# Setup phase reordered: query and output weight preparation and the last eight value projections moved in among the key projections

A Trainium2 kernel in raw Bass, reviewed for correctness before it was run.

## The reference

~~~python
import numpy as np
import jax
import jax.numpy as jnp
def _softmax(x, axis=-1):
    return jax.nn.softmax(x, axis=axis)
def _gelu(x):
    return jax.nn.gelu(x, approximate=True)
def _silu(x):
    return jax.nn.silu(x)
def _sigmoid(x):
    return jax.nn.sigmoid(x)
def _layernorm(x, axis=-1, eps=1e-05):
    m = jnp.mean(x, axis=axis, keepdims=True)
    v = jnp.var(x, axis=axis, keepdims=True)
    return (x - m) / jnp.sqrt(v + eps)
def _scatter_add(tgt, idx, src, axis=0):
    return tgt.at[idx].add(src)
def _segment_sum(src, seg, n):
    return jax.ops.segment_sum(src, seg, n)
kernel_name = 'mk_xattn_seq_d1_seqx_r2_ee4a18'
def setup_inputs(seed: int=0):
    np.random.seed(seed)
    _w = jnp.asarray
    def _rec_inputs():
        import jax
        import jax.numpy as jnp
        _rk = jax.random.key(seed)
        x = 7.22e-05 + 1 * jax.random.normal(jax.random.fold_in(_rk, 1), (32, 512, 512), jnp.float32)
        _lenS = 512 - jax.random.randint(jax.random.fold_in(_rk, 7), (32,), 0, max(1, 512 // 4) + 1, jnp.int32)
        _lenS2 = 77 - jax.random.randint(jax.random.fold_in(_rk, 8), (32,), 0, max(1, 77 // 4) + 1, jnp.int32)
        _ctx_1024P = jax.random.normal(jax.random.fold_in(_rk, 11), (32, 16, 512), jnp.float32)
        _ctx_1024c = jax.random.dirichlet(jax.random.fold_in(_rk, 511), 0.3 * jnp.ones((16,), jnp.float32), (32, 77))
        _ctx_1024t = jnp.einsum('bsk,bkd->bsd', _ctx_1024c, _ctx_1024P)
        _ctx_1024t = _ctx_1024t * jax.lax.rsqrt(jnp.mean(jnp.square(_ctx_1024t)) + 1e-12) * 0.953939
        ctx_1024 = 4.13588e-05 + 0.999923 * (_ctx_1024t + 0.3 * jax.random.normal(jax.random.fold_in(_rk, 611), (32, 77, 512), jnp.float32))
        return (x, ctx_1024)
    x, ctx_1024 = _rec_inputs()
    def _L0_xattn_setup():
        import jax, jax.numpy as jnp
        import numpy as np
        EPS = 1e-06
        ROPE_BASE = 10000.0
        def rmsnorm(x, w):
            return x * jax.lax.rsqrt(jnp.mean(x * x, axis=-1, keepdims=True) + EPS) * w
        def rope(t, offset, head_dim):
            T = t.shape[1]
            half = head_dim // 2
            inv_freq = 1.0 / ROPE_BASE ** (jnp.arange(0, half, dtype=jnp.float32) / half)
            pos = jnp.arange(T, dtype=jnp.float32) + offset
            ang = pos[:, None] * inv_freq[None, :]
            cos = jnp.concatenate([jnp.cos(ang), jnp.cos(ang)], axis=-1)[None, :, None, :]
            sin = jnp.concatenate([jnp.sin(ang), jnp.sin(ang)], axis=-1)[None, :, None, :]
            t1, t2 = (t[..., :half], t[..., half:])
            rot = jnp.concatenate([-t2, t1], axis=-1)
            return t * cos + rot * sin
        key = jax.random.key(seed)
        ks = jax.random.split(key, 6)
        B, Td, Te, d = (4, 1024, 1024, 512)
        s = 1.0 / np.sqrt(d)
        return {'x': jax.random.normal(ks[0], (B, Td, d), jnp.float32), 'encoder_out': jax.random.normal(ks[1], (B, Te, d), jnp.float32), 'norm_w': jnp.ones((d,), jnp.float32), 'Wq': jax.random.normal(ks[2], (d, d), jnp.float32) * s, 'Wkv': jax.random.normal(ks[3], (2 * d, d), jnp.float32) * s, 'Wo': jax.random.normal(ks[4], (d, d), jnp.float32) * s, 'decoder_offset': 0}
    _L0_xattn_all = _L0_xattn_setup()
    _L0_xattn_in = {k: v for k, v in _L0_xattn_all.items() if k in ('norm_w', 'Wq', 'Wkv', 'Wo')}
    del _L0_xattn_all
    return {'x': x, 'ctx_1024': ctx_1024, 'L0_xattn_norm_w': _L0_xattn_in['norm_w'], 'L0_xattn_Wq': _L0_xattn_in['Wq'], 'L0_xattn_Wkv': _L0_xattn_in['Wkv'], 'L0_xattn_Wo': _L0_xattn_in['Wo']}
def reference(x, ctx_1024, L0_xattn_norm_w, L0_xattn_Wq, L0_xattn_Wkv, L0_xattn_Wo):
    import jax
    import jax.numpy as jnp
    def _L0_xattn_ref(x, encoder_out, norm_w, Wq, Wkv, Wo, decoder_offset):
        import jax, jax.numpy as jnp
        import numpy as np
        EPS = 1e-06
        ROPE_BASE = 10000.0
        def rmsnorm(x, w):
            return x * jax.lax.rsqrt(jnp.mean(x * x, axis=-1, keepdims=True) + EPS) * w
        def rope(t, offset, head_dim):
            T = t.shape[1]
            half = head_dim // 2
            inv_freq = 1.0 / ROPE_BASE ** (jnp.arange(0, half, dtype=jnp.float32) / half)
            pos = jnp.arange(T, dtype=jnp.float32) + offset
            ang = pos[:, None] * inv_freq[None, :]
            cos = jnp.concatenate([jnp.cos(ang), jnp.cos(ang)], axis=-1)[None, :, None, :]
            sin = jnp.concatenate([jnp.sin(ang), jnp.sin(ang)], axis=-1)[None, :, None, :]
            t1, t2 = (t[..., :half], t[..., half:])
            rot = jnp.concatenate([-t2, t1], axis=-1)
            return t * cos + rot * sin
        B, Td, d = x.shape
        Te = encoder_out.shape[1]
        H = 16
        D = d // H
        residual = x
        h = rmsnorm(x, norm_w)
        q = (h @ Wq.T).reshape(B, Td, H, D)
        kv = (encoder_out @ Wkv.T).reshape(B, Te, 2, H, D)
        k, v = (kv[:, :, 0], kv[:, :, 1])
        q = rope(q, decoder_offset, D)
        k = rope(k, 0, D)
        scale = 1.0 / np.sqrt(D)
        scores = jnp.einsum('bqhd,bkhd->bhqk', q, k) * scale
        attn = jax.nn.softmax(scores, axis=-1)
        out = jnp.einsum('bhqk,bkhd->bqhd', attn, v).reshape(B, Td, d)
        out = out @ Wo.T
        return residual + out
    x = _L0_xattn_ref(x, ctx_1024, L0_xattn_norm_w, L0_xattn_Wq, L0_xattn_Wkv, L0_xattn_Wo, 0)
    return x
_drawn_inputs = setup_inputs
def setup_inputs(seed=0):
    import zlib
    import numpy as np
    out = dict(_drawn_inputs(seed))
    spreads = {'L0_xattn_norm_w': (1.0, 0.2)}
    factors = {}
    for name, (base, spread) in spreads.items():
        noise = np.random.default_rng([zlib.crc32(name.encode()), seed]).standard_normal(out[name].shape)
        drawn = base * np.exp(spread * noise) if base else spread * noise
        out[name] = jnp.asarray(drawn.astype(out[name].dtype))
    for name, factor in factors.items():
        out[name] = (out[name] * factor).astype(out[name].dtype)
    return out
~~~

## The kernel before

This version passed the check below.

Parts that the change does not touch are left out, as marked.

~~~python
from contextlib import ExitStack
import concourse.bass as bass
from concourse import mybir
F32 = mybir.dt.float32
F16 = mybir.dt.float16
ALU = mybir.AluOpType
ACT = mybir.ActivationFunctionType
AX = mybir.AxisListType
ABSMAX = bass.bass_isa.ReduceOp.absmax
P = 128
B, T, D = 32, 512, 512
S = 77
H, HD = 16, 32
KT = D // P
TT = T // P
G = H * HD // P
J = P // HD
UNITS = B * G
NTOK = B * S
CT = (NTOK + P - 1) // P
KCHUNK = (T // S) * S
EPS = 1e-6
TINY = 1e-30
W_TOP = 64.0
H_GAIN = 64.0
Q_TOP = 0.125
Q_GAIN = Q_TOP / (W_TOP * H_GAIN)
K_TOP = 8.0
O_TOP = 256.0
STACK = 3 * HD + 2
FIRST, LAST = -3, B + 2
LOOP_FROM, LOOP_TO = 4, B - 4
LO_V = 1
SWAP = [(d + HD // 2) % HD for d in range(HD)]
C_ID, C_COSQ, C_SINQ = 0, P, P + T
C_COSK, C_SINK = P + 2 * T, P + 2 * T + S
C_END = P + 2 * T + 2 * S
def shape_constants():
# ... lines 39 to 43 left out
    feature = np.arange(P) % HD
    sign = np.where(feature < half, -1.0, 1.0).astype(np.float32)[:, None]
    column = np.arange(T)
    q_pos = (TT * (column % P) + column // P).astype(np.float32)
    q_ang = freq.astype(np.float32)[feature % half][:, None] * q_pos[None, :]
    k_ang = freq.astype(np.float32)[feature % half][:, None] * np.arange(S, dtype=np.float32)[None, :]
    c[:, C_COSQ:C_COSQ + T] = np.cos(q_ang) * np.float32(Q_GAIN)
    c[:, C_SINQ:C_SINQ + T] = np.sin(q_ang) * sign * np.float32(Q_GAIN)
    c[:, C_COSK:C_COSK + S] = np.cos(k_ang)
    c[:, C_SINK:C_SINK + S] = np.sin(k_ang) * sign
    return c
def wait_from_first(eng, sem, value):
    if not isinstance(value, int) or value > 0:
        eng.wait_ge(sem, value)
class Slot:
    def __init__(self, pair, parity, g, steady):
# ... lines 60 to 71 left out
class Input:
    def __init__(self, nc, ctx, x, ident):
        sb = lambda name, shape, dt=F32: ctx.enter_context(nc.sbuf_tensor(name, shape, dt))
        sem = lambda name: ctx.enter_context(nc.semaphore(name))
# ... lines 76 to 110 left out
                                     ALU.pow).then_inc(self.rstd_b, 1)
    def normalise(self, act, t):
        b, half, par, j = t.unit(-8)
        act.wait_ge(self.rstd_b, t.s + 9)
        if j == 0:
            wait_from_first(act, self.turned, 4 * (b - 2) + 4)
        self.nc.scalar.activation(self.x_norm[:, par, j, :], self.x_in[:, par, j, :], ACT.Copy,
                                  scale=self.rstd[:, j:j + 1]).then_inc(self.normed, 1)
    def turn(self, pe, t, bank):
        b, half, par = t.batch(1)
        for j in range(TT):
            mm = self.nc.tensor.transpose(bank[:, j * P:(j + 1) * P],
                                          self.x_norm[:, par, j, t.g * P:(t.g + 1) * P], self.ident)
        mm.then_inc(self.turned, 1)
    def high(self, act, t, bank):
        b, half, par = t.batch(1)
        act.wait_ge(self.turned, t.s + 5)
        self.nc.scalar.activation(self.h_t[:, par, 0, t.g, :], bank[:, :], ACT.Copy).then_inc(self.h_hi, 1)
    def low(self, dve, t, bank):
        b, half, par = t.batch(1)
        dve.wait_ge(self.h_hi, t.s + 5)
        self.nc.vector.tensor_tensor(self.h_t[:, par, 1, t.g, :], bank[:, :], self.h_t[:, par, 0, t.g, :],
                                     ALU.subtract).then_inc(self.h_lo, 1)
def setup_block(nc, sb_keep, inp, x_ctx, norm_w, w_q, w_kv, w_o, consts_in, k_hi_dram, k_lo_dram, v_dram):
    consts, wq, wo, scales = sb_keep
    ident = consts[:, C_ID:C_ID + P]
    V, K, Q, O = range(4)
    mats = [w_kv[D:2 * D, :], w_kv[0:D, :], w_q, w_o]
    chunks = [(c, min(KCHUNK, NTOK - c)) for c in range(0, NTOK, KCHUNK)]
    k_items = [(q, m) for q in range(len(chunks)) for m in range(G)]
    NK = len(k_items)
    fill = [Slot(i // 2, i % 2, g, False) for i in range(FIRST, 0) for g in range(G)]
    CRING = 6
    BANKS, DIAGS = 3, 4
    def tokens(t):
        return min(P, NTOK - t * P)
    order = [("square", 0), ("norm", 0), ("gain", V), ("turn", "c", 0, 0), ("square", 1), ("norm", 1), ("turn", "c", 1, 0)]
    order += [("turn", "w", V, k) for k in range(KT)] + [("square", 2), ("gain", K)]
    beside = {t: [("turn", "w", K, t)] for t in range(KT)}
    for n in range(2 * KT):
        beside.setdefault(1 + n, []).append(("w_square", *divmod(n, KT)))
    beside.setdefault(CT - 7, []).append(("gain", Q))
    for k in range(KT):
        beside.setdefault(CT - 6 + k, []).append(("turn", "w", Q, k))
    beside.setdefault(CT - 4, []).append(("gain", O))
    for k in range(KT):
        beside.setdefault(CT - 2 + k // 2, []).append(("turn", "w", O, k))
    for q, (c, cols) in enumerate(chunks):
        beside.setdefault(min((c + cols + P - 1) // P, CT - 1), []).append(("table", q))
    for t in range(CT):
        if t + 3 < CT:
            order.append(("square", t + 3))
        if t + 2 < CT:
            order.append(("norm", t + 2))
        order.append(("value", t))
        if t + 2 < CT:
            order.append(("turn", "c", t + 2, 0))
        order.append(("spread", t))
        order += beside.get(t, [])
    order.append(("scales",))
    for n in range(NK):
        order.append(("key", n))
        order += [("fill", fill[f]) for f in range(n * len(fill) // (NK - G), (n + 1) * len(fill) // (NK - G)) if f < len(fill)]
    turns = [step for step in order if step[0] == "turn"]
    number = {step: z for z, step in enumerate(turns)}
    with ExitStack() as ctx:
        sb = lambda name, shape, dt=F32: ctx.enter_context(nc.sbuf_tensor(name, shape, dt))
        sem = lambda name: ctx.enter_context(nc.semaphore(name))
        ps = lambda name, shape: ctx.enter_context(nc.psum_tensor(name, shape, F32))
        w_nat = sb("w_nat", [P, 2, KT, D])
        kv_t = sb("kv_t", [P, 2, 2, KT, D], F16)
        w_col = sb("w_col", [P, KT])
        q_col = sb("q_col", [P, KT])
        c_nat = sb("c_nat", [P, CRING, D])
        c_norm = sb("c_norm", [P, 2, D])
        c_t = sb("c_t", [P, 2, KT, NTOK], F16)
        c_mean = sb("c_mean", [P, CT])
        c_floor = sb("c_floor", [P, CT])
        c_scale = sb("c_scale", [P, CT])
        c_size = sb("c_size", [P, CT])
        c_diag = sb("c_diag", [P, DIAGS, P])
        n_row = sb("n_row", [P, NTOK])
        n_sin = sb("n_sin", [P, NTOK])
        v_row = sb("v_row", [P, 2, D])
        swapped = sb("k_swapped", [P, 2, KCHUNK])
        cos_part = sb("k_cos_part", [P, 2, KCHUNK])
        sin_part = sb("k_sin_part", [P, 2, KCHUNK])
        k_rot = sb("k_rot", [P, 2, KCHUNK])
        k_part = sb("k_part", [P, 2, 2, KCHUNK], F16)
        s_junk = sb("s_junk", [P, D], F16)
        w_square = sb("w_square", [P, 2 * KT])
        ones = sb("ones", [P, P])
        tiny = sb("tiny", [P, 1])
        halves = sb("halves", [P, 2])
        tops = sb("tops", [P, 8])
        top_all = sb("top_all", [P, 8])
        w_top = sb("w_top", [P, 4])
        inv = sb("inv", [P, 4])
        gain = sb("gain", [P, 4])
        bound2 = sb("bound2", [P, 2])
        root = sb("root", [P, 2])
        bound = sb("bound", [P, 2])
        bound_inv = sb("bound_inv", [P, 2])
        k_gain = sb("k_gain", [P, 1])
        product = sb("product", [P, 2])
        tp = ps("tp", [P, BANKS, D])
        hp = ps("hp", [P, T])
# ... lines 218 to 236 left out
        hi_done = sem("hi_done")
        lo_done = sem("lo_done")
        v_done = sem("v_done")
        v_copied = sem("v_copied")
# ... lines 241 to 243 left out
        rooted = sem("rooted")
        scaled = sem("scaled")
        step_done = sem("step_done")
        sined, tabled = sem("sined"), sem("tabled")
# ... lines 248 to 258 left out
            eng.wait_ge(k_read, n + 1)
            eng.wait_ge(k_sin, n + 1)
            if n >= 2:
                eng.wait_ge(k_lo, n - 1)
            if n >= 1:
                eng.wait_ge(k_full, n)
            do.tensor_tensor(k_rot[:, n % 2, 0:size(n)], cos_part[:, n % 2, 0:size(n)],
                             sin_part[:, n % 2, 0:size(n)], ALU.add).then_inc(k_full, 1)
        @block.sync
        def _(sp):
            def load_w(m):
                if m >= 2:
                    sp.wait_ge(turned, number["turn", "w", m - 2, KT - 1] + 1)
                    sp.wait_ge(w_squared, 2 * KT)
                    sp.wait_ge(gained, m - 1)
                sp.dma_start(w_nat[:, m % 2, :, :], mats[m].rearrange("(t p) d -> p t d", p=P)).then_inc(w_in[m % 2], 16)
            def load_c(t):
                n = tokens(t)
                if t >= CRING:
                    sp.wait_ge(c_normed, t - CRING + 1)
                sp.dma_start(c_nat[0:n, t % CRING, :], x_ctx[t * P:t * P + n, :]).then_inc(c_in[t % CRING], 16)
            load_c(0)
            sp.dma_start(consts[:, C_ID:C_ID + P], consts_in[:, C_ID:C_ID + P]).then_inc(ident_in, 16)
            load_w(V)
            for t in range(1, 4):
                load_c(t)
            load_w(K)
            sp.dma_start(w_col[:, :], norm_w.rearrange("(k p) -> p k", p=P), allow_slow_non_contiguous=True).then_inc(col_in, 16)
            for t in range(4, CT):
                load_c(t)
                if t == CRING:
                    sp.dma_start(consts[:, P:C_END], consts_in[:, P:C_END]).then_inc(const_in, 16)
                if t in (CT - 6, CT - 3):
                    load_w({CT - 6: Q, CT - 3: O}[t])
            for b in range(2):
                sp.dma_start(inp.x_in[:, b, :, :], inp.x_load[b]).then_inc(inp.x_got[b], 16)
            def store_keys(n):
                q, m = k_items[n]
                c, cols = chunks[q]
                rows = slice(m * P, (m + 1) * P)
                sp.wait_ge(k_hi, n + 1)
                sp.dma_start(k_hi_dram[rows, c:c + cols], k_part[:, n % 2, 0, 0:cols]).then_inc(k_out[n % 2], 16)
                sp.wait_ge(k_lo, n + 1)
                sp.dma_start(k_lo_dram[rows, c:c + cols], k_part[:, n % 2, 1, 0:cols]).then_inc(k_out[n % 2], 16)
            for step in order:
                if step[0] == "key" and step[1] >= 2:
                    store_keys(step[1] - 2)
                elif step[0] == "fill" and step[1].i == -1 and step[1].g == 0:
                    sp.wait_ge(inp.normed, TT)
                    sp.dma_start(inp.x_in[:, 0, :, :], inp.x_load[2]).then_inc(inp.x_got[0], 16)
            store_keys(NK - 2)
            store_keys(NK - 1)
            for n in range(2):
                sp.wait_ge(k_out[n], 32 * ((NK + 1 - n) // 2))
                sp.wait_ge(v_out[n], 16 * ((CT + 1 - n) // 2))
        @block.tensor
        def _(pe):
            pe.wait_ge(ident_in, 16)
            pe.wait_ge(set_ready, 6)
            for step in order:
                if step[0] == "turn":
                    z = number[step]
                    if z >= BANKS:
                        pe.wait_ge(lo_done, z - BANKS + 1)
                    _, what, m, k = step
                    if what == "w":
                        pe.wait_ge(w_in[m % 2], 16 * (m // 2 + 1))
                        for t in range(KT):
                            mm = nc.tensor.transpose(tp[:, z % BANKS, t * P:(t + 1) * P],
                                                     w_nat[:, m % 2, t, k * P:(k + 1) * P], ident)
                    else:
                        t, n = m, tokens(m)
                        pe.wait_ge(c_normed, t + 1)
                        for k in range(KT):
                            mm = nc.tensor.transpose(tp[:, z % BANKS, k * P:k * P + n],
                                                     c_norm[0:n, t % 2, k * P:(k + 1) * P], ident[0:n, 0:n])
                    mm.then_inc(turned, 1)
                elif step[0] == "spread":
                    t, n = step[1], tokens(step[1])
                    pe.wait_ge(c_diagonal, t + 1)
                    wait_from_first(pe, n_copied, t)
                    nc.tensor.matmul(hp[:, 0:n], ones[0:n, :], c_diag[0:n, t % DIAGS, 0:n],
                                     start=True, stop=True).then_inc(n_spread, 1)
                elif step[0] == "value":
                    t, rows = step[1], tokens(step[1])
                    last = max(number["turn", "c", t, 0], number["turn", "w", V, KT - 1])
                    pe.wait_ge(lo_done, last + 1)
                    if t >= 2:
                        pe.wait_ge(v_copied, t - 1)
                    for k in range(KT):
                        for h, w in ((0, 0), (0, 1), (1, 0)):
                            mm = nc.tensor.matmul(vp[0:rows, t % 2, :], c_t[:, h, k, t * P:t * P + rows],
                                                  kv_t[:, V, w, k, :], start=(k == 0 and h == 0 and w == 0),
                                                  stop=(k == KT - 1 and h == 1))
                    mm.then_inc(v_done, 1)
                elif step[0] == "key":
                    n = step[1]
                    q, m = k_items[n]
                    c, cols = chunks[q]
                    if n == 0:
                        pe.wait_ge(lo_done, len(turns))
                    if n >= 2:
                        pe.wait_ge(k_read, n - 1)
                    for k in range(KT):
                        for w, h in ((0, 0), (0, 1), (1, 0)):
                            mm = nc.tensor.matmul(kp[:, n % 2, 0:cols], kv_t[:, K, w, k, m * P:(m + 1) * P],
                                                  c_t[:, h, k, c:c + cols], start=(k == 0 and h == 0 and w == 0),
                                                  stop=(k == KT - 1 and w == 1))
                    mm.then_inc(k_done, 1)
                elif step[0] == "fill" and step[1].batch_ok(1):
                    t = step[1]
                    if t.g == 0:
                        pe.wait_ge(inp.normed, TT)
                        pe.wait_ge(n_copied, CT)
                    wait_from_first(pe, inp.h_lo, t.s + 4)
                    inp.turn(pe, t, hp)
        def item(step):
            z = number[step]
            _, what, m, k = step
            src = tp[:, z % BANKS, :]
            if what == "c":
                n = tokens(m)
                src = src.rearrange("p (k n) -> p k n", k=KT)[:, :, 0:n]
                return src, [c_t[:, part, :, m * P:m * P + n] for part in range(2)], None
            dst = [(kv_t[:, m, part, k, :] if m in (V, K) else (wq, wo)[m - Q][:, part, k, :]) for part in range(2)]
            return src, dst, (q_col[:, k:k + 1] if m == Q else gain[:, m:m + 1])
        @block.scalar
        def _(act):
            taken = []
            def square(sem, rows, src, dst, scale):
                if taken:
                    act.wait_ge(taken[-1], taken.count(taken[-1]))
                nc.scalar.activation(s_junk[0:rows, :], src, ACT.Square, scale=scale, accum_out=dst).then_inc(sem, 1)
                taken.append(sem)
            def key_high(n):
                act.wait_ge(scaled, 1)
                act.wait_ge(k_full, n + 1)
                if n >= 2:
                    act.wait_ge(k_out[n % 2], 32 * (n // 2))
                nc.scalar.activation(k_part[:, n % 2, 0, 0:size(n)], k_rot[:, n % 2, 0:size(n)], ACT.Copy,
                                     scale=k_gain[:, :]).then_inc(k_hi, 1)
            act.wait_ge(set_ready, 6)
            for step in order:
                if step[0] == "square":
                    t, n = step[1], tokens(step[1])
                    act.wait_ge(c_in[t % CRING], 16 * (t // CRING + 1))
                    square(c_squared, n, c_nat[0:n, t % CRING, :], c_mean[0:n, t:t + 1], D ** -0.5 / H_GAIN)
                elif step[0] == "turn":
                    src, dst, scale = item(step)
                    act.wait_ge(turned, number[step] + 1)
                    if step[1] == "w":
                        act.wait_ge(gained, step[2] + 1)
                    nc.scalar.activation(dst[0], src, ACT.Copy, scale=1.0 if scale is None else scale).then_inc(hi_done, 1)
                elif step[0] == "w_square":
                    _, m, t = step
                    act.wait_ge(w_in[m % 2], 16)
                    square(w_squared, P, w_nat[:, m, t, :], w_square[:, m * KT + t:m * KT + t + 1], D ** -0.5)
                elif step[0] == "spread":
                    t, n = step[1], tokens(step[1])
                    act.wait_ge(n_spread, t + 1)
                    nc.scalar.activation(n_row[:, t * P:t * P + n], hp[:, 0:n], ACT.Copy).then_inc(n_copied, 1)
                elif step[0] == "value":
                    t, rows = step[1], tokens(step[1])
                    act.wait_ge(v_done, t + 1)
# ... lines 423 to 428 left out
                    act.dma_start(v_dram[t * P:t * P + rows, :], v_row[0:rows, t % 2, :]).then_inc(v_out[t % 2], 16)
                elif step[0] == "key" and step[1] >= 1:
                    key_high(step[1] - 1)
                elif step[0] == "fill":
                    t = step[1]
                    if t.has(-9):
# ... lines 435 to 437 left out
                    if t.has(-8):
                        inp.normalise(act, t)
            key_high(NK - 1)
        @block.gpsimd
        def _(pool):
# ... lines 443 to 445 left out
            nc.gpsimd.memset(halves[:, :], 0.5).then_inc(set_ready, 1)
            nc.gpsimd.memset(c_floor[:, CT - 1:CT], 0.0).then_inc(set_ready, 1)
            pool.wait_ge(set_ready, 6)
            reduced = 0
            for step in order:
                if step[0] == "square":
                    t, n = step[1], tokens(step[1])
# ... lines 453 to 456 left out
                    nc.gpsimd.tensor_tensor(c_scale[0:n, t:t + 1], c_floor[0:n, t:t + 1], inp.minus_half[0:n, :],
                                            ALU.pow).then_inc(c_rooted, 1)
                elif step[0] == "gain":
                    m = step[1]
                    pool.wait_ge(top_in, m + 1 + (m >= Q))
                    if m == Q:
                        nc.gpsimd.partition_all_reduce(top_all[:, 4:5], tops[:, 4:5], P, ABSMAX).then_inc(top_out, 1)
                    nc.gpsimd.partition_all_reduce(top_all[:, m:m + 1], tops[:, m:m + 1], P, ABSMAX).then_inc(top_out, 1)
                elif step[0] == "scales":
                    pool.wait_ge(row_top_in, 3)
                    nc.gpsimd.partition_all_reduce(top_all[:, 5:8], tops[:, 5:8], P, ABSMAX).then_inc(row_top_out, 1)
                    pool.wait_ge(bounded2, 1)
                    nc.gpsimd.tensor_tensor(root[:, :], bound2[:, :], halves[:, :], ALU.pow).then_inc(rooted, 1)
                elif step[0] == "key":
                    n = step[1]
                    q, m = k_items[n]
# ... lines 473 to 477 left out
                    nc.gpsimd.tensor_tensor(sin_part[:, n % 2, 0:size(n)], swapped[:, n % 2, 0:size(n)],
                                            n_sin[:, c:c + cols], ALU.mult).then_inc(k_sin, 1)
                    if n % 3 < 2:
                        key_sum(pool, nc.gpsimd, n)
                elif step[0] == "fill" and step[1].has(-9):
                    inp.root(pool, step[1])
        @block.vector
        def _(dve):
# ... lines 486 to 490 left out
            def key_low(n):
                dve.wait_ge(k_hi, n + 1)
                nc.vector.scalar_tensor_tensor(out=k_part[:, n % 2, 1, 0:size(n)], in0=k_rot[:, n % 2, 0:size(n)],
                                               scalar=k_gain[:, :], in1=k_part[:, n % 2, 0, 0:size(n)],
                                               op0=ALU.mult, op1=ALU.subtract).then_inc(k_lo, 1)
            nc.vector.memset(ones[:, :], 1.0).then_inc(set_ready, 1)
            dve.wait_ge(ident_in, 16)
            for step in order:
                if step[0] == "turn":
                    src, dst, scale = item(step)
                    dve.wait_ge(hi_done, number[step] + 1)
                    if scale is None:
                        nc.vector.tensor_tensor(dst[1], src, dst[0], ALU.subtract).then_inc(lo_done, 1)
                    else:
                        nc.vector.scalar_tensor_tensor(out=dst[1], in0=src, scalar=scale, in1=dst[0],
                                                       op0=ALU.mult, op1=ALU.subtract).then_inc(lo_done, 1)
                elif step[0] == "gain":
                    m = step[1]
                    if m == Q:
# ... lines 510 to 516 left out
                    link(nc.vector.tensor_scalar(w_top[:, m:m + 1], top_all[:, m:m + 1],
                                                 top_all[:, 4:5] if m == Q else 1.0, TINY, ALU.mult, ALU.max))
                    link(nc.vector.reciprocal(inv[:, m:m + 1], w_top[:, m:m + 1]))
                    last = nc.vector.tensor_scalar(gain[:, m:m + 1], inv[:, m:m + 1], W_TOP, None, ALU.mult)
                    if m == Q:
                        link(last)
                        last = nc.vector.tensor_scalar(q_col[:, :], w_col[:, :], gain[:, m:m + 1], None, ALU.mult)
                    last.then_inc(gained, 1)
                elif step[0] == "norm":
                    t, n = step[1], tokens(step[1])
                    dve.wait_ge(c_rooted, t + 1)
                    if t >= 2:
                        dve.wait_ge(turned, number["turn", "c", t - 2, 0] + 1)
                    nc.vector.tensor_scalar(c_norm[0:n, t % 2, :], c_nat[0:n, t % CRING, :], c_scale[0:n, t:t + 1], None,
                                            ALU.mult).then_inc(c_normed, 1)
                    nc.vector.reciprocal(c_size[0:n, t:t + 1], c_scale[0:n, t:t + 1]).then_inc(c_sized, 1)
                    dve.wait_ge(c_sized, t + 1)
                    if t >= DIAGS:
                        dve.wait_ge(n_spread, t - DIAGS + 1)
                    nc.vector.tensor_scalar(c_diag[0:n, t % DIAGS, :], ident[0:n, :], c_size[0:n, t:t + 1], None,
                                            ALU.mult).then_inc(c_diagonal, 1)
                elif step[0] == "table":
                    q = step[1]
                    c, cols = chunks[q]
                    dve.wait_ge(const_in, 16)
                    dve.wait_ge(n_copied, (c + cols + P - 1) // P)
                    n_chunk, sin_chunk = (a[:, c:c + cols].rearrange("p (b s) -> p b s", s=S) for a in (n_row, n_sin))
                    cos_k, sin_k = (consts[:, col:col + S].unsqueeze(1).to_broadcast([P, cols // S, S])
                                    for col in (C_COSK, C_SINK))
                    nc.vector.tensor_tensor(sin_chunk, n_chunk, sin_k, ALU.mult).then_inc(sined, 1)
                    dve.wait_ge(sined, q + 1)
                    nc.vector.tensor_tensor(n_chunk, n_chunk, cos_k, ALU.mult).then_inc(tabled, 1)
                elif step[0] == "scales":
                    dve.wait_ge(w_squared, 2 * KT)
                    for m in (V, K):
                        nc.vector.tensor_reduce(tops[:, 5 + m:6 + m], w_square[:, m * KT:(m + 1) * KT],
                                                AX.X, ALU.max).then_inc(row_top_in, 1)
                    dve.wait_ge(c_floored, CT)
                    nc.vector.tensor_reduce(tops[:, 7:8], c_floor[:, :], AX.X, ALU.max).then_inc(row_top_in, 1)
                    dve.wait_ge(row_top_out, 1)
                    nc.vector.tensor_scalar(bound2[:, :], top_all[:, 5:7], top_all[:, 7:8], TINY,
                                            ALU.mult, ALU.max).then_inc(bounded2, 1)
                    dve.wait_ge(rooted, 1)
                    link(nc.vector.scalar_tensor_tensor(out=bound[:, :], in0=root[:, :], scalar=D * H_GAIN, in1=gain[:, 0:2],
                                                        op0=ALU.mult, op1=ALU.mult))
                    link(nc.vector.reciprocal(bound_inv[:, :], bound[:, :]))
                    nc.vector.tensor_scalar(scales[:, 1:2], bound_inv[:, V:V + 1], O_TOP, None, ALU.mult)
                    nc.vector.tensor_scalar(k_gain[:, :], bound_inv[:, K:K + 1], K_TOP, None, ALU.mult)
                    nc.vector.tensor_scalar(product[:, 0:1], w_top[:, Q:Q + 1], w_top[:, K:K + 1],
                                            HD ** -0.5 / (Q_TOP * K_TOP * W_TOP), ALU.mult, ALU.mult)
                    link(nc.vector.tensor_scalar(product[:, 1:2], w_top[:, O:O + 1], w_top[:, V:V + 1],
                                                 1.0 / (W_TOP * W_TOP * O_TOP), ALU.mult, ALU.mult))
                    nc.vector.tensor_tensor(scales[:, 0:1], product[:, 0:1], bound[:, K:K + 1], ALU.mult)
                    nc.vector.tensor_tensor(scales[:, 2:3], product[:, 1:2], bound[:, V:V + 1], ALU.mult).then_inc(scaled, 1)
                elif step[0] == "key":
                    n = step[1]
                    q, m = k_items[n]
                    c, cols = chunks[q]
                    dve.wait_ge(tabled, q + 1)
                    dve.wait_ge(k_done, n + 1)
                    if n >= 2:
                        dve.wait_ge(k_sin, n - 1)
                        dve.wait_ge(k_full, n - 1)
                    nc.vector.tensor_tensor(cos_part[:, n % 2, 0:size(n)], kp[:, n % 2, 0:size(n)],
                                            n_row[:, c:c + cols], ALU.mult)
                    nc.vector.stream_shuffle(swapped[:, n % 2, 0:size(n)], kp[:, n % 2, 0:size(n)], SWAP).then_inc(k_read, 1)
                    if n >= 1:
                        if n % 3 == 0:
                            key_sum(dve, nc.vector, n - 1)
                        key_low(n - 1)
                elif step[0] == "fill" and step[1].batch_ok(1):
                    inp.low(dve, step[1], hp)
            if NK % 3 == 0:
                key_sum(dve, nc.vector, NK - 1)
            key_low(NK - 1)
def attention_block(nc, sb_keep, inp, x, out, k_hi_dram, k_lo_dram, v_dram):
    consts, wq, wo, scales = sb_keep
    ident = consts[:, C_ID:C_ID + P]
    cos_q = consts[:, C_COSQ:C_COSQ + T]
    sin_q = consts[:, C_SINQ:C_SINQ + T]
    exp_scale, v_gain, out_scale = scales[:, 0:1], scales[:, 1:2], scales[:, 2:3]
    x_tile = x.rearrange("b (p j) d -> b j p d", j=TT)
    out_tile = out.rearrange("b (p j) d -> b j p d", j=TT)
    k_hi_heads = k_hi_dram.rearrange("(h d) (b s) -> b d h s", d=HD, s=S)
    k_lo_heads = k_lo_dram.rearrange("(h d) (b s) -> b d h s", d=HD, s=S)
    k_hi_groups = k_hi_dram.rearrange("(g j d) (b s) -> b j d g s", j=J, d=HD, s=S)
    v_batch = v_dram.rearrange("(b s) d -> b s d", s=S)
    READY = 3
    with ExitStack() as ctx:
        sb = lambda name, shape, dt=F32: ctx.enter_context(nc.sbuf_tensor(name, shape, dt))
        ps = lambda name, shape: ctx.enter_context(nc.psum_tensor(name, shape, F32))
        sem = lambda name: ctx.enter_context(nc.semaphore(name))
# ... lines 609 to 633 left out
        SPARE = 4
# ... lines 635 to 670 left out
        def _(sp):
# ... lines 672 to 680 left out
            def slot(t):
# ... lines 682 to 705 left out
                if g == 0 and t.batch_ok(0):
# ... lines 707 to 711 left out
                    settle(t)
                    for part, src in enumerate((k_hi_heads, k_hi_heads, k_lo_heads)):
                        sp.dma_start(k_stack[part * HD:(part + 1) * HD, par, :, :], src[b]).then_inc(k_got[par], 16)
                if g == 2 and t.batch_ok(1):
# ... lines 716 to 719 left out
                if g % 2 == 0 and t.has(2):
# ... lines 721 to 724 left out
                    for j in range(J):
                        rows = slice(j * HD, (j + 1) * HD)
                        for part, src in enumerate((0, 1, 0)):
                            sp.dma_start(q_stack[part * HD:(part + 1) * HD, h:h + 2, j, :],
                                         q_part[rows, h:h + 2, src, :]).then_inc(stacked[h // 2], 16)
# ... lines 730 to 733 left out
        def _(pe):
            def slot(t):
# ... lines 736 to 802 left out
                if t.batch_ok(1):
# ... lines 804 to 808 left out
                    if not t.steady:
                        wait_from_first(pe, h_lo, s + 4)
                    inp.turn(pe, t, turn_bank(t))
                if t.has(10):
                    b, half, par, j = t.unit(10)
# ... lines 814 to 824 left out
                if t.has(1):
                    pe.wait_ge(max_lo, s)
                    if t.batch_ok(1) and (t.steady or s >= SPARE):
                        pe.wait_ge(h_lo, s + 5)
                    elif t.has(0) and s >= SPARE:
                        pe.wait_ge(q_read, s + 1)
                    if not t.steady:
# ... lines 832 to 878 left out
        def _(pool):
# ... lines 880 to 882 left out
            def slot(t):
# ... lines 884 to 891 left out
                if t.has(0):
                    pool.wait_ge(q_read, s + 1)
                    wait_from_first(pool, q_full, s)
                    nc.gpsimd.tensor_tensor(sin_part[:, :], swapped[:, :], sin_q, ALU.mult).then_inc(q_sin, 1)
                if t.has(4):
                    pool.wait_ge(p_hi, s - 3)
# ... lines 898 to 901 left out
        def _(dve):
            nc.vector.memset(k_diag[:, :, :, :], 0.0).then_inc(zeroed, 1)
            nc.vector.tensor_copy(ident16[:, :], ident).then_inc(ready, 1)
            def slot(t):
# ... lines 906 to 911 left out
                if t.has(11):
# ... lines 913 to 915 left out
                    nc.vector.scalar_tensor_tensor(out=res[:, j, :], in0=b_ps[:, :], scalar=out_scale, in1=res[:, j, :],
                                                   op0=ALU.mult, op1=ALU.add).then_inc(added, 1)
                if t.has(6):
                    dve.wait_ge(valued, s - 5)
# ... lines 920 to 924 left out
                    nc.vector.tensor_tensor(
                        o_norm[:, :, :].rearrange("p (b q) (j c) -> p b (q j) c", b=2, c=HD), o_heads[:, :, :, 0:HD],
                        recip[:, :].rearrange("p (b n) -> p b n", b=2).unsqueeze(3).to_broadcast([P, 2, TT * J // 2, HD]),
                        ALU.mult).then_inc(o_full, 1)
                if t.has(5):
                    u = (g + 1) % 2
# ... lines 931 to 933 left out
                if t.has(0):
                    dve.wait_ge(q_done, s + 1)
                    wait_from_first(dve, q_sin, s)
                    wait_from_first(dve, q_full, s)
                    nc.vector.tensor_tensor(cos_part[:, :], a_ps[:, :], cos_q, ALU.mult)
                    nc.vector.stream_shuffle(swapped[:, :], a_ps[:, :], SWAP).then_inc(q_read, 1)
                if t.has(6):
# ... lines 941 to 955 left out
                if g == 2 and t.batch_ok(0):
                    b, half, par = t.batch(0)
                    dve.wait_ge(v_hi, b + 1)
                    nc.vector.scalar_tensor_tensor(
                        out=v_part[:, par, :, HD + 1:2 * HD + 1], in0=v_sb[:, par, :].rearrange("s (h d) -> s h d", d=HD),
                        scalar=v_gain[0:S, :], in1=v_part[:, par, :, 0:HD], op0=ALU.mult, op1=ALU.subtract).then_inc(v_lo, 1)
                if t.batch_ok(1):
                    inp.low(dve, t, turn_bank(t))
            run(dve, slot)
def cross_attention(nc, x, ctx_in, norm_w, w_q, w_kv, w_o, consts_in, out):
    with ExitStack() as ctx:
        sb = lambda name, shape, dt: ctx.enter_context(nc.sbuf_tensor(name, shape, dt))
        k_hi_dram = nc.dram_tensor("k_hi_dram", [D, NTOK], F16, kind="Internal").ap()
        k_lo_dram = nc.dram_tensor("k_lo_dram", [D, NTOK], F16, kind="Internal").ap()
        v_dram = nc.dram_tensor("v_dram", [NTOK, D], F32, kind="Internal").ap()
        keep = (
            sb("consts", [P, C_END], F32),
            sb("wq", [P, 2, KT, D], F16),
            sb("wo", [P, 2, KT, D], F16),
            sb("scales", [P, 4], F32),
        )
        inp = Input(nc, ctx, x, keep[0][:, C_ID:C_ID + P])
# ... lines 978 to 980 left out
def kernel(x, ctx_1024, L0_xattn_norm_w, L0_xattn_Wq, L0_xattn_Wkv, L0_xattn_Wo):
# ... lines 982 to 991 left out
    aps = [nc.dram_tensor(name, a.shape, mybir.dt.from_np(a.dtype), kind="ExternalInput").ap()
           for name, a in arrays.items()]
    out = nc.dram_tensor("out", (B, T, D), F32, kind="ExternalOutput").ap()
# ... lines 995 to 997 left out
~~~

## The change

The setup phase should reach the key projections sooner. The scaling and transposition of `w_q` and `w_o`, together with the last eight value tiles (`LATE = 8`), leave the context loop and are spread between the 24 key items through a `late` table. The first key now waits only for the last context transpose. The `scales` step publishes `k_gain` early, and a new `undo` step computes the scales for the softmax exponent and the output once the query and output weight maxima are known.

~~~diff
--- before.py
+++ after.py
@@ -139,8 +139,9 @@
     chunks = [(c, min(KCHUNK, NTOK - c)) for c in range(0, NTOK, KCHUNK)]
     k_items = [(q, m) for q in range(len(chunks)) for m in range(G)]
     NK = len(k_items)
     fill = [Slot(i // 2, i % 2, g, False) for i in range(FIRST, 0) for g in range(G)]
+    LATE = 8
     CRING = 6
     BANKS, DIAGS = 3, 4
     def tokens(t):
         return min(P, NTOK - t * P)
@@ -148,30 +149,32 @@
     order += [("turn", "w", V, k) for k in range(KT)] + [("square", 2), ("gain", K)]
     beside = {t: [("turn", "w", K, t)] for t in range(KT)}
     for n in range(2 * KT):
         beside.setdefault(1 + n, []).append(("w_square", *divmod(n, KT)))
-    beside.setdefault(CT - 7, []).append(("gain", Q))
-    for k in range(KT):
-        beside.setdefault(CT - 6 + k, []).append(("turn", "w", Q, k))
-    beside.setdefault(CT - 4, []).append(("gain", O))
-    for k in range(KT):
-        beside.setdefault(CT - 2 + k // 2, []).append(("turn", "w", O, k))
     for q, (c, cols) in enumerate(chunks):
         beside.setdefault(min((c + cols + P - 1) // P, CT - 1), []).append(("table", q))
     for t in range(CT):
         if t + 3 < CT:
             order.append(("square", t + 3))
         if t + 2 < CT:
             order.append(("norm", t + 2))
-        order.append(("value", t))
+        if t < CT - LATE:
+            order.append(("value", t))
         if t + 2 < CT:
             order.append(("turn", "c", t + 2, 0))
         order.append(("spread", t))
         order += beside.get(t, [])
     order.append(("scales",))
+    late = {1: [("gain", Q)], 8: [("gain", O), ("undo",)]}
+    for m, first in ((Q, 3), (O, 10)):
+        for k in range(KT):
+            late.setdefault(first + k, []).append(("turn", "w", m, k))
+    for n in range(LATE):
+        late.setdefault(NK - 1 - 3 * (LATE - 1 - n), []).append(("value", CT - LATE + n))
     for n in range(NK):
         order.append(("key", n))
         order += [("fill", fill[f]) for f in range(n * len(fill) // (NK - G), (n + 1) * len(fill) // (NK - G)) if f < len(fill)]
+        order += late.get(n, [])
     turns = [step for step in order if step[0] == "turn"]
     number = {step: z for z, step in enumerate(turns)}
     with ExitStack() as ctx:
         sb = lambda name, shape, dt=F32: ctx.enter_context(nc.sbuf_tensor(name, shape, dt))
@@ -287,12 +290,11 @@
             for t in range(4, CT):
                 load_c(t)
                 if t == CRING:
                     sp.dma_start(consts[:, P:C_END], consts_in[:, P:C_END]).then_inc(const_in, 16)
-                if t in (CT - 6, CT - 3):
-                    load_w({CT - 6: Q, CT - 3: O}[t])
-            for b in range(2):
+            for b, m in enumerate((Q, O)):
                 sp.dma_start(inp.x_in[:, b, :, :], inp.x_load[b]).then_inc(inp.x_got[b], 16)
+                load_w(m)
             def store_keys(n):
                 q, m = k_items[n]
                 c, cols = chunks[q]
                 rows = slice(m * P, (m + 1) * P)
@@ -355,9 +357,9 @@
                     n = step[1]
                     q, m = k_items[n]
                     c, cols = chunks[q]
                     if n == 0:
-                        pe.wait_ge(lo_done, len(turns))
+                        pe.wait_ge(lo_done, number["turn", "c", CT - 1, 0] + 1)
                     if n >= 2:
                         pe.wait_ge(k_read, n - 1)
                     for k in range(KT):
                         for w, h in ((0, 0), (0, 1), (1, 0)):
@@ -560,15 +562,16 @@
                     link(nc.vector.scalar_tensor_tensor(out=bound[:, :], in0=root[:, :], scalar=D * H_GAIN, in1=gain[:, 0:2],
                                                         op0=ALU.mult, op1=ALU.mult))
                     link(nc.vector.reciprocal(bound_inv[:, :], bound[:, :]))
                     nc.vector.tensor_scalar(scales[:, 1:2], bound_inv[:, V:V + 1], O_TOP, None, ALU.mult)
-                    nc.vector.tensor_scalar(k_gain[:, :], bound_inv[:, K:K + 1], K_TOP, None, ALU.mult)
+                    nc.vector.tensor_scalar(k_gain[:, :], bound_inv[:, K:K + 1], K_TOP, None, ALU.mult).then_inc(scaled, 1)
+                elif step[0] == "undo":
                     nc.vector.tensor_scalar(product[:, 0:1], w_top[:, Q:Q + 1], w_top[:, K:K + 1],
                                             HD ** -0.5 / (Q_TOP * K_TOP * W_TOP), ALU.mult, ALU.mult)
                     link(nc.vector.tensor_scalar(product[:, 1:2], w_top[:, O:O + 1], w_top[:, V:V + 1],
                                                  1.0 / (W_TOP * W_TOP * O_TOP), ALU.mult, ALU.mult))
                     nc.vector.tensor_tensor(scales[:, 0:1], product[:, 0:1], bound[:, K:K + 1], ALU.mult)
-                    nc.vector.tensor_tensor(scales[:, 2:3], product[:, 1:2], bound[:, V:V + 1], ALU.mult).then_inc(scaled, 1)
+                    nc.vector.tensor_tensor(scales[:, 2:3], product[:, 1:2], bound[:, V:V + 1], ALU.mult)
                 elif step[0] == "key":
                     n = step[1]
                     q, m = k_items[n]
                     c, cols = chunks[q]
~~~

## The check

The check is the build for the chip, then a run in the instruction-level simulator with its race detector on. The run must end, and the outputs must be finite and agree with the reference within bounds. The ways it can end:

A. it passes
B. a data race: two accesses to the same memory (SBUF, PSUM or DRAM) that nothing orders, a PSUM bank conflict among them
C. a semaphore race: a wait that different increments can meet, or an increment or clear that is not ordered with a wait and can change what the wait sees
D. deadlock or hang: instructions wait on each other for ever, whether the build finds the cycle, the simulator stops, or the run times out
E. NaN or inf turns up in an output or on the way
F. wrong values: finite, but they differ from the reference by more than the check allows
G. a read of memory that was never written or still holds another tile's data, or an access out of bounds
H. the build refuses the kernel: no space, an operand or instruction that the hardware rules do not allow, or a check of the builder such as low-precision accumulation
I. the chip stops the program with an error

## The review, before the run

Sizes: `NTOK` = 2464, `CT` = 20, six key chunks, `NK` = 24. `late` holds gain Q at 1, Q turns at 3–6, gain O and undo at 8, O turns at 10–13, and values 12..19 at 2, 5, 8, …, 23. Every key is below 24, so no step is lost.

**Relaxed wait before key 0.** This is the place that deserves the least trust. It is now `number["turn", "c", CT - 1, 0] + 1` instead of `len(turns)`. The key items together read `kv_t[:, K]` and all of `c_t`. The K turns sit at t = 0..3 and context turn 19 at t = 17, so all have numbers up to the awaited one. `lo_done` rises in DVE order after `hi_done`, so both halves are covered. The old count would have deadlocked here.

**Turn ring `tp`.** Numbers come from the new order. PE waits for `lo_done` at `z - BANKS + 1`, which keeps three banks safe. Q and O turns write `wq` and `wo`, which no other setup step reads.

**Weight slots.** Q reuses V's slot and O reuses K's. `load_w` still waits for the last turn of the old matrix, all eight `w_squared`, and `gained` 1 or 2. All of these happen by the end of the context loop, so SP does not stall before `store_keys`. `w_in` reaches 32, as `16 * (m // 2 + 1)` expects.

**Gains.** Order stays V, K, Q, O, so Pool's `top_in` waits of 1, 2, 4, 5 hold. Gain Q now follows `scales`, but `tops` and `top_all` columns 2–4 are disjoint from 5–7. ACT's turn waits for `gained` 3 or 4, after `q_col` or the O gain is written. DVE's low half follows through `hi_done`.

**`scaled` and `k_gain`.** The single increment is now on the `k_gain` write. `key_high` waits for it, and `key_low` is ordered through `k_hi`. `bound` was linked in `scales`, `w_top[:, O]` is linked in gain O just before `undo`, and `product` is linked. `scales[:, 0:1]` and `[:, 2:3]` are read only in the attention block, after setup ends. `scales[:, 1:2]` already had no increment of its own.

**Late values.** They stay in order 0..19, so `v_copied` ≥ t−1 and the two `vp` banks work as before. `tp`, `hp`, and two banks each for `kp` and `vp` would fill exactly eight PSUM banks. The allocation of the last two is out of sight, but the old key step never waited for `v_copied`, so sharing would already have raced. SP's final waits of 160 per `v_out` semaphore match ten stores each.

**Deadlock.**
- PE key n needs only `k_read` n−1, so it runs ahead of ACT and DVE.
- ACT at step n needs `k_full` n, from Pool key n−1 or DVE key n, and then `v_done` or `turned` from PE at the same step.
- DVE's gain Q blocks on Pool after key 1. Pool there needs `k_read` 2, already given, and its own `k_full`.
- DVE's gain O blocks on Pool after key 8. Pool needs `k_read` 9 and, for the earlier sums, `k_lo` values already produced. `key_sum(8)` belongs to DVE at key 9, so Pool does not wait for it.
- Fill f8 at n = 14 precedes value 16 on every engine involved, so `h_hi` and `h_lo` close.
- Tail: ACT's value 19 needs PE value 19 after key 23, and `key_high(23)` needs DVE's final `key_sum`. No cycle.

**Other engines.** SP, PE, ACT and Pool ignore `undo`, since their branches test exact names. There are no new tiles or operand shapes. Arithmetic is unchanged, so numerics should not move.

What remains is risk in unseen lines, chiefly ACT's value evacuation and Pool's key waits. Both use indices whose own order did not change.

A 0.90, B 0.03, C 0.01, D 0.03, E 0.005, F 0.01, G 0.005, H 0.005, I 0.005

Forecast: A

## The result

The version passed the check.

## An earlier try

An earlier version of this change read memory that it had not written, or went out of bounds:

~~~text
RuntimeError: Attempt to read data for sbuf tensor w_top (id: 46) accessed memory that's uninitialized
~~~

From that version to this one:

~~~diff
--- before.py
+++ after.py
@@ -158,19 +158,19 @@
         if t + 2 < CT:
             order.append(("norm", t + 2))
         if t < CT - LATE:
             order.append(("value", t))
         if t + 2 < CT:
             order.append(("turn", "c", t + 2, 0))
         order.append(("spread", t))
         order += beside.get(t, [])
     order.append(("scales",))
-    late = {1: [("gain", Q)], 8: [("gain", O)]}
+    late = {1: [("gain", Q)], 8: [("gain", O), ("undo",)]}
     for m, first in ((Q, 3), (O, 10)):
         for k in range(KT):
             late.setdefault(first + k, []).append(("turn", "w", m, k))
     for n in range(LATE):
         late.setdefault(NK - 1 - 3 * (LATE - 1 - n), []).append(("value", CT - LATE + n))
     for n in range(NK):
         order.append(("key", n))
         order += [("fill", fill[f]) for f in range(n * len(fill) // (NK - G), (n + 1) * len(fill) // (NK - G)) if f < len(fill)]
         order += late.get(n, [])
@@ -557,25 +557,26 @@
                     nc.vector.tensor_reduce(tops[:, 7:8], c_floor[:, :], AX.X, ALU.max).then_inc(row_top_in, 1)
                     dve.wait_ge(row_top_out, 1)
                     nc.vector.tensor_scalar(bound2[:, :], top_all[:, 5:7], top_all[:, 7:8], TINY,
                                             ALU.mult, ALU.max).then_inc(bounded2, 1)
                     dve.wait_ge(rooted, 1)
                     link(nc.vector.scalar_tensor_tensor(out=bound[:, :], in0=root[:, :], scalar=D * H_GAIN, in1=gain[:, 0:2],
                                                         op0=ALU.mult, op1=ALU.mult))
                     link(nc.vector.reciprocal(bound_inv[:, :], bound[:, :]))
                     nc.vector.tensor_scalar(scales[:, 1:2], bound_inv[:, V:V + 1], O_TOP, None, ALU.mult)
-                    nc.vector.tensor_scalar(k_gain[:, :], bound_inv[:, K:K + 1], K_TOP, None, ALU.mult)
+                    nc.vector.tensor_scalar(k_gain[:, :], bound_inv[:, K:K + 1], K_TOP, None, ALU.mult).then_inc(scaled, 1)
+                elif step[0] == "undo":
                     nc.vector.tensor_scalar(product[:, 0:1], w_top[:, Q:Q + 1], w_top[:, K:K + 1],
                                             HD ** -0.5 / (Q_TOP * K_TOP * W_TOP), ALU.mult, ALU.mult)
                     link(nc.vector.tensor_scalar(product[:, 1:2], w_top[:, O:O + 1], w_top[:, V:V + 1],
                                                  1.0 / (W_TOP * W_TOP * O_TOP), ALU.mult, ALU.mult))
                     nc.vector.tensor_tensor(scales[:, 0:1], product[:, 0:1], bound[:, K:K + 1], ALU.mult)
-                    nc.vector.tensor_tensor(scales[:, 2:3], product[:, 1:2], bound[:, V:V + 1], ALU.mult).then_inc(scaled, 1)
+                    nc.vector.tensor_tensor(scales[:, 2:3], product[:, 1:2], bound[:, V:V + 1], ALU.mult)
                 elif step[0] == "key":
                     n = step[1]
                     q, m = k_items[n]
                     c, cols = chunks[q]
                     dve.wait_ge(tabled, q + 1)
                     dve.wait_ge(k_done, n + 1)
                     if n >= 2:
                         dve.wait_ge(k_sin, n - 1)
                         dve.wait_ge(k_full, n - 1)
~~~

## Which parts matter

Each of these was run through the same check:

- the change without its part at lines 359 to 359 (from `pe.wait_ge(lo_done, len(turns))`) of the kernel before: deadlocked ("DeadlockException: Deadlock detected! / simulate(): machine quiescent with 44 timeline(s) still parked — deadlock: /   core 0 I-102: parked on SemWait { wait: SyncWait { sync_type: semaphore, id: 152, ant_name: Some("k_hi"), wait_mode: sem_ge_imm, wait_value: Some(1), wait_reg: None }, receive_overhead_ns: 0 }")
- the change without its part at lines 564 to 570 (from `nc.vector.tensor_scalar(k_gain[:, :], bound_inv[:, K:K + 1], K_TOP, No`) of the kernel before: read memory that it had not written, or went out of bounds ("RuntimeError: Attempt to read data for sbuf tensor w_top (id: 46) accessed memory that's uninitialized")

## Why

**The wait before key 0.** The new order holds 36 turns: 20 of context and 16 of weights. V and K turns finish by t = 3, so the turn of context tile 19 is number 27. The line `pe.wait_ge(lo_done, number["turn", "c", CT - 1, 0] + 1)` therefore asks for 28. DVE raises `lo_done` in code order, each time after `hi_done`, so 28 covers both halves of `c_t` and `kv_t[:, K]`, which is what the key items read.

The old `len(turns)` would ask for 36. The run that kept the old line deadlocked. In PE's code, key 0 comes first and the Q and O turns come after keys 3–6 and 10–13. PE at key 0 would wait for `lo_done` increments that need its own later transposes. The report names a waiter on `k_hi` at 1. That fits SP's `store_keys(0)`, a downstream victim: no key was produced, so none reached `key_high`.

**The split of `scales`.** This step runs before key 0, while gain Q now runs after key 1 and gain O after key 8. The first `product` line reads `w_top[:, Q:Q + 1]`, which only gain Q writes. The earlier try left those lines in `scales` and stopped on a read of `w_top`. The run without the edit at lines 564 to 570 failed the same way. The list `8: [("gain", O), ("undo",)]` puts the reads behind both gains in DVE's own order, and `link(...)` on `w_top` covers the write just before.

**The moved increment.** `scaled` now rises on the `k_gain` write, and `act.wait_ge(scaled, 1)` stands in `key_high`. A plausible slip is to carry the increment into `undo`, on the last line. In DVE's code `key_low(0)` stands in key 1, ahead of `undo` after key 8. In ACT's code `key_high(0)` stands in key 1. DVE would wait for `k_hi`, ACT for `scaled`, and DVE could never reach `undo`. Not run.

**Late weight loads.** `load_w` still waits for the last turn of the slot's old matrix, for `w_squared` at 8 and for `gained` at `m - 1`. All of these are met by the end of the context loop, before any key, so SP is not held ahead of `store_keys`. The gains stay in the order V, K, Q, O, so the waits `m + 1 + (m >= Q)`, which are 1, 2, 4, 5, still fit.

**Late values.** Values 12 to 19 follow keys 2, 5, …, 23 and keep their order, so `pe.wait_ge(v_copied, t - 1)` still guards the two `vp` halves. Earlier, all values preceded all keys. ACT evacuated value 19 before it took the last O turn, so the old wait on all 36 turns also implied that the `vp` reads were over. The new wait does not imply it. Safety now rests on `vp` and `kp` holding different banks. The whole version passed with the race detector on, which agrees with that.

**What stays open.** The allocation of `kp` and `vp`, the body of `link` and the first waits of Pool's key step are among the lines left out. The reordered loads and the late values were not run apart from the rest. Nothing shown says whether the reordering saves time.

## On a chip

The Trainium skill's VectorE page says that program order alone does not make a same-engine read after write safe on the chip. `undo` depends on `link` for `w_top` and `product`, and the body of `link` is among the lines left out. No chip run and no timing is shown, so the gain in speed is open too.

## The review in hindsight

The forecast was right. The deciding step was the count at key 0: K turns at t = 0..3, context turn 19 at t = 17, and the remark that "The old count would have deadlocked here." A run with the old line confirmed it. The check that "`w_top[:, O]` is linked in gain O just before `undo`" covered half of the other deciding place. The review did not spell out that `w_top[:, Q]` is unwritten at `scales`, which is why the split is needed and what the earlier try hit.

One argument was faulty: "the old key step never waited for `v_copied`, so sharing would already have raced." The old wait for all 36 turns implied it. In the old order the last two O turns were beside t = 19, after value 19. ACT is in order, so their `hi_done`, and with it `lo_done`, came after ACT had emptied value 19. Shared banks could thus have been safe before and raced after the change. The review's other argument makes separate banks likely but does not prove them: with two banks each for `kp` and `vp`, the four tensors fit eight banks without sharing, but the allocation is not shown.

## What to carry to other kernels

When steps move later in a schedule that several engines share, recount every wait written as "all of them": the old total here asked PE for its own later work, and the run deadlocked. When a producer moves, find each reader of what it writes; moving the gains without the lines that read `w_top` stopped on uninitialised memory. Before relaxing a broad wait, list the other orderings it implied through an in-order engine and find what replaces each.
